# Encoder attention: softmax normalisation moved into the probability transpose through per-row diagonal matrices

A Trainium2 kernel in raw Bass, reviewed for correctness before it was run.

## The reference

~~~python
import numpy as np
import jax
import jax.numpy as jnp
def _softmax(x, axis=-1):
    return jax.nn.softmax(x, axis=axis)
def _gelu(x):
    return jax.nn.gelu(x, approximate=True)
def _silu(x):
    return jax.nn.silu(x)
def _sigmoid(x):
    return jax.nn.sigmoid(x)
def _layernorm(x, axis=-1, eps=1e-05):
    m = jnp.mean(x, axis=axis, keepdims=True)
    v = jnp.var(x, axis=axis, keepdims=True)
    return (x - m) / jnp.sqrt(v + eps)
def _scatter_add(tgt, idx, src, axis=0):
    return tgt.at[idx].add(src)
def _segment_sum(src, seg, n):
    return jax.ops.segment_sum(src, seg, n)
kernel_name = 'mk_lm_tower_d1_tok_ids1024_r4_3bb9a3'
def setup_inputs(seed: int=0):
    np.random.seed(seed)
    _w = jnp.asarray
    def _rec_inputs():
        import jax
        import jax.numpy as jnp
        _rk = jax.random.key(seed)
        x = jax.random.randint(jax.random.fold_in(_rk, 1), (8, 256), 0, 29991, jnp.int32)
        return x
    x = _rec_inputs()
    def _L0_tok_setup():
        import jax, jax.numpy as jnp
        import numpy as np
        import math
        B, S, D, H, L, F, V = (8, 125, 256, 16, 4, 1024, 7500)
        DK = D // H
        EPS = 1e-06
        def _layer_norm(x, a, b):
            mean = jnp.mean(x, axis=-1, keepdims=True)
            var = jnp.sum((x - mean) ** 2, axis=-1, keepdims=True) / (x.shape[-1] - 1)
            return a * (x - mean) / (jnp.sqrt(var) + EPS) + b
        def _pos_encoding(seq_len, d_model):
            pos = np.arange(seq_len, dtype=np.float32)[:, None]
            div = np.exp(np.arange(0, d_model, 2, dtype=np.float32) * -(math.log(10000.0) / d_model))
            pe = np.zeros((seq_len, d_model), dtype=np.float32)
            pe[:, 0::2] = np.sin(pos * div)
            pe[:, 1::2] = np.cos(pos * div)
            return jnp.asarray(pe)
        key = jax.random.key(seed)
        ks = jax.random.split(key, 12)
        s = 0.02
        return {'x': jax.random.randint(ks[0], (B, S), 0, V), 'emb': jax.random.normal(ks[1], (V, D), jnp.float32) * s, 'attn_w': jax.random.normal(ks[2], (L, 4, D, D), jnp.float32) * s, 'attn_b': jnp.zeros((L, 4, D), jnp.float32), 'ln_a': jnp.ones((L, 2, D), jnp.float32), 'ln_b': jnp.zeros((L, 2, D), jnp.float32), 'w1': jax.random.normal(ks[3], (L, D, F), jnp.float32) * s, 'b1': jnp.zeros((L, F), jnp.float32), 'w2': jax.random.normal(ks[4], (L, F, D), jnp.float32) * s, 'b2': jnp.zeros((L, D), jnp.float32), 'norm_a': jnp.ones((D,), jnp.float32), 'norm_b': jnp.zeros((D,), jnp.float32)}
    _L0_tok_all = _L0_tok_setup()
    _L0_tok_in = {k: v for k, v in _L0_tok_all.items() if k in ('emb', 'attn_w', 'attn_b', 'ln_a', 'ln_b', 'w1', 'b1', 'w2', 'b2', 'norm_a', 'norm_b')}
    del _L0_tok_all
    def _L0_attn_setup():
        import jax, jax.numpy as jnp
        import numpy as np
        HEADS = 16
        DIM_HEAD = 64
        SEG = 128
        P = 16
        def rmsnorm(x, g, eps=1e-06):
            var = jnp.mean(x * x, axis=-1, keepdims=True)
            return x * jax.lax.rsqrt(var + eps) * g
        key = jax.random.key(seed)
        ks = jax.random.split(key, 6)
        B, S, D = (2, 1024, 256)
        inner = HEADS * DIM_HEAD
        return {'x': jax.random.normal(ks[0], (B, S, D), jnp.float32), 'gamma': jnp.ones((D,), jnp.float32), 'w_qkv': jax.random.normal(ks[1], (D, inner * 3), jnp.float32) * D ** (-0.5), 'w_out': jax.random.normal(ks[2], (inner, D), jnp.float32) * inner ** (-0.5), 'pm_k': jax.random.normal(ks[3], (HEADS, P, DIM_HEAD), jnp.float32) * 0.02, 'pm_v': jax.random.normal(ks[4], (HEADS, P, DIM_HEAD), jnp.float32) * 0.02}
    _L0_attn_all = _L0_attn_setup()
    _L0_attn_in = {k: v for k, v in _L0_attn_all.items() if k in ('gamma', 'w_qkv', 'w_out', 'pm_k', 'pm_v')}
    del _L0_attn_all
    def _L0_ffn_setup():
        import math
        import jax, jax.numpy as jnp
        import numpy as np
        B, T, D, H, E, K, S = (4, 1024, 256, 512, 16, 2, 2)
        ROUTE_SCALE = 1.0
        def _swiglu(x, w1, w3, w2):
            return jax.nn.silu(x @ w1) * (x @ w3) @ w2
        key = jax.random.key(seed)
        ks = jax.random.split(key, 9)
        s = 0.02
        return {'x': jax.random.normal(ks[0], (B, T, D), jnp.float32), 'gate_w': jax.random.normal(ks[1], (D, E), jnp.float32) * s, 'gate_b': jnp.zeros((E,), jnp.float32), 'ew1': jax.random.normal(ks[2], (E, D, H), jnp.float32) * s, 'ew3': jax.random.normal(ks[3], (E, D, H), jnp.float32) * s, 'ew2': jax.random.normal(ks[4], (E, H, D), jnp.float32) * s, 'sw1': jax.random.normal(ks[5], (S, D, H), jnp.float32) * s, 'sw3': jax.random.normal(ks[6], (S, D, H), jnp.float32) * s, 'sw2': jax.random.normal(ks[7], (S, H, D), jnp.float32) * s}
    _L0_ffn_all = _L0_ffn_setup()
    _L0_ffn_in = {k: v for k, v in _L0_ffn_all.items() if k in ('gate_w', 'gate_b', 'ew1', 'ew3', 'ew2', 'sw1', 'sw3', 'sw2')}
    del _L0_ffn_all
    return {'x': x, 'L0_tok_emb': _L0_tok_in['emb'], 'L0_tok_attn_w': _L0_tok_in['attn_w'], 'L0_tok_attn_b': _L0_tok_in['attn_b'], 'L0_tok_ln_a': _L0_tok_in['ln_a'], 'L0_tok_ln_b': _L0_tok_in['ln_b'], 'L0_tok_w1': _L0_tok_in['w1'], 'L0_tok_b1': _L0_tok_in['b1'], 'L0_tok_w2': _L0_tok_in['w2'], 'L0_tok_b2': _L0_tok_in['b2'], 'L0_tok_norm_a': _L0_tok_in['norm_a'], 'L0_tok_norm_b': _L0_tok_in['norm_b'], 'L0_attn_gamma': _L0_attn_in['gamma'], 'L0_attn_w_qkv': _L0_attn_in['w_qkv'], 'L0_attn_w_out': _L0_attn_in['w_out'], 'L0_attn_pm_k': _L0_attn_in['pm_k'], 'L0_attn_pm_v': _L0_attn_in['pm_v'], 'L0_ffn_gate_w': _L0_ffn_in['gate_w'], 'L0_ffn_gate_b': _L0_ffn_in['gate_b'], 'L0_ffn_ew1': _L0_ffn_in['ew1'], 'L0_ffn_ew3': _L0_ffn_in['ew3'], 'L0_ffn_ew2': _L0_ffn_in['ew2'], 'L0_ffn_sw1': _L0_ffn_in['sw1'], 'L0_ffn_sw3': _L0_ffn_in['sw3'], 'L0_ffn_sw2': _L0_ffn_in['sw2']}
def reference(x, L0_tok_emb, L0_tok_attn_w, L0_tok_attn_b, L0_tok_ln_a, L0_tok_ln_b, L0_tok_w1, L0_tok_b1, L0_tok_w2, L0_tok_b2, L0_tok_norm_a, L0_tok_norm_b, L0_attn_gamma, L0_attn_w_qkv, L0_attn_w_out, L0_attn_pm_k, L0_attn_pm_v, L0_ffn_gate_w, L0_ffn_gate_b, L0_ffn_ew1, L0_ffn_ew3, L0_ffn_ew2, L0_ffn_sw1, L0_ffn_sw3, L0_ffn_sw2):
    import jax
    import jax.numpy as jnp
    def _L0_tok_ref(x, emb, attn_w, attn_b, ln_a, ln_b, w1, b1, w2, b2, norm_a, norm_b):
        import jax, jax.numpy as jnp
        import numpy as np
        import math
        B, S, D, H, L, F, V = (8, 125, 256, 16, 4, 1024, 7500)
        DK = D // H
        EPS = 1e-06
        def _layer_norm(x, a, b):
            mean = jnp.mean(x, axis=-1, keepdims=True)
            var = jnp.sum((x - mean) ** 2, axis=-1, keepdims=True) / (x.shape[-1] - 1)
            return a * (x - mean) / (jnp.sqrt(var) + EPS) + b
        def _pos_encoding(seq_len, d_model):
            pos = np.arange(seq_len, dtype=np.float32)[:, None]
            div = np.exp(np.arange(0, d_model, 2, dtype=np.float32) * -(math.log(10000.0) / d_model))
            pe = np.zeros((seq_len, d_model), dtype=np.float32)
            pe[:, 0::2] = np.sin(pos * div)
            pe[:, 1::2] = np.cos(pos * div)
            return jnp.asarray(pe)
        b, s = x.shape
        h = emb[x] + _pos_encoding(s, D)
        inv_sqrt_dk = 1.0 / math.sqrt(DK)
        for l in range(L):
            y = _layer_norm(h, ln_a[l, 0], ln_b[l, 0])
            qkv = jnp.einsum('bsd,tde->tbse', y, attn_w[l, :3]) + attn_b[l, :3][:, None, None, :]
            q, k, v = [t.reshape(b, s, H, DK).transpose(0, 2, 1, 3) for t in qkv]
            scores = jnp.einsum('bhqd,bhkd->bhqk', q, k) * inv_sqrt_dk
            p = jax.nn.softmax(scores, axis=-1)
            o = jnp.einsum('bhqk,bhkd->bhqd', p, v).transpose(0, 2, 1, 3).reshape(b, s, D)
            h = h + o @ attn_w[l, 3] + attn_b[l, 3]
            y = _layer_norm(h, ln_a[l, 1], ln_b[l, 1])
            h = h + jax.nn.relu(y @ w1[l] + b1[l]) @ w2[l] + b2[l]
        return _layer_norm(h, norm_a, norm_b)
    def _L0_attn_ref(x, gamma, w_qkv, w_out, pm_k, pm_v):
        import jax, jax.numpy as jnp
        import numpy as np
        HEADS = 16
        DIM_HEAD = 64
        SEG = 128
        P = 16
        def rmsnorm(x, g, eps=1e-06):
            var = jnp.mean(x * x, axis=-1, keepdims=True)
            return x * jax.lax.rsqrt(var + eps) * g
        B, S, D = x.shape
        pad = -S % SEG
        Sp = S + pad
        nw = Sp // SEG
        h = rmsnorm(x, gamma)
        qkv = h @ w_qkv
        q, k, v = jnp.split(qkv, 3, axis=-1)
        def fold(t):
            t = jnp.pad(t, ((0, 0), (0, pad), (0, 0)))
            t = t.reshape(B, nw, SEG, HEADS, DIM_HEAD)
            return t.transpose(0, 1, 3, 2, 4)
        q, k, v = (fold(q), fold(k), fold(v))
        pmk = jnp.broadcast_to(pm_k, (B, nw, HEADS, P, DIM_HEAD))
        pmv = jnp.broadcast_to(pm_v, (B, nw, HEADS, P, DIM_HEAD))
        k = jnp.concatenate([pmk, k], axis=3)
        v = jnp.concatenate([pmv, v], axis=3)
        scale = DIM_HEAD ** (-0.5)
        sim = jnp.einsum('bwhid,bwhjd->bwhij', q, k) * scale
        qi = jnp.arange(SEG)[:, None]
        kj = jnp.arange(SEG + P)[None, :] - P
        mask = (kj < 0) | (qi >= kj)
        sim = jnp.where(mask, sim, -jnp.inf)
        attn = jax.nn.softmax(sim, axis=-1)
        out = jnp.einsum('bwhij,bwhjd->bwhid', attn, v)
        out = out.transpose(0, 1, 3, 2, 4).reshape(B, Sp, HEADS * DIM_HEAD)
        out = out[:, :S]
        return out @ w_out
    def _L0_ffn_ref(x, gate_w, gate_b, ew1, ew3, ew2, sw1, sw3, sw2):
        import math
        import jax, jax.numpy as jnp
        import numpy as np
        B, T, D, H, E, K, S = (4, 1024, 256, 512, 16, 2, 2)
        ROUTE_SCALE = 1.0
        def _swiglu(x, w1, w3, w2):
            return jax.nn.silu(x @ w1) * (x @ w3) @ w2
        Bx, Tx, Dx = x.shape
        flat = x.reshape(-1, Dx)
        N = flat.shape[0]
        n_experts = gate_w.shape[1]
        logits = flat @ gate_w
        scores = jax.nn.softmax(logits.astype(jnp.float32), -1) + gate_b
        _, topi = jax.lax.top_k(scores, K)
        weights = jnp.take_along_axis(logits, topi, axis=-1) * ROUTE_SCALE
        weights = weights.astype(flat.dtype)
        capacity = math.ceil(N * K / n_experts * 1.25)
        def per_expert(gid, w1, w3, w2):
            match = topi == gid
            assigned = match.any(-1)
            w_tok = jnp.sum(jnp.where(match, weights, 0.0), -1)
            wm = jnp.where(assigned, w_tok, -jnp.inf)
            vals, idx = jax.lax.top_k(wm, capacity)
            valid = assigned[idx]
            xs = flat[idx]
            y = _swiglu(xs, w1, w3, w2) * jnp.where(valid, vals, 0.0)[:, None]
            return (idx, y)
        idxs, ys = jax.vmap(per_expert)(jnp.arange(n_experts), ew1, ew3, ew2)
        out = jnp.zeros_like(flat).at[idxs.reshape(-1)].add(ys.reshape(-1, Dx))
        shared = jax.vmap(lambda w1, w3, w2: _swiglu(flat, w1, w3, w2))(sw1, sw3, sw2)
        out = out + shared.mean(0)
        return out.reshape(Bx, Tx, Dx)
    h = _L0_tok_ref(x, L0_tok_emb, L0_tok_attn_w, L0_tok_attn_b, L0_tok_ln_a, L0_tok_ln_b, L0_tok_w1, L0_tok_b1, L0_tok_w2, L0_tok_b2, L0_tok_norm_a, L0_tok_norm_b)
    h = h + _L0_attn_ref(_layernorm(h, axis=-1), L0_attn_gamma, L0_attn_w_qkv, L0_attn_w_out, L0_attn_pm_k, L0_attn_pm_v)
    h = h + _L0_ffn_ref(_layernorm(h, axis=-1), L0_ffn_gate_w, L0_ffn_gate_b, L0_ffn_ew1, L0_ffn_ew3, L0_ffn_ew2, L0_ffn_sw1, L0_ffn_sw3, L0_ffn_sw2)
    return h
_drawn_inputs = setup_inputs
def setup_inputs(seed=0):
    import zlib
    import numpy as np
    out = dict(_drawn_inputs(seed))
    spreads = {'L0_tok_attn_b': (0.0, 0.1),
     'L0_tok_ln_a': (1.0, 0.2),
     'L0_tok_ln_b': (0.0, 0.1),
     'L0_tok_b1': (0.0, 0.1),
     'L0_tok_b2': (0.0, 0.1),
     'L0_tok_norm_a': (1.0, 0.2),
     'L0_tok_norm_b': (0.0, 0.1),
     'L0_attn_gamma': (1.0, 0.2),
     'L0_ffn_gate_b': (0.0, 0.8)}
    factors = {'L0_attn_pm_k': 8.0,
     'L0_attn_pm_v': 8.0,
     'L0_ffn_gate_w': 8.0,
     'L0_ffn_ew1': 8.0,
     'L0_ffn_ew3': 8.0,
     'L0_ffn_ew2': 8.0,
     'L0_ffn_sw1': 4.096,
     'L0_ffn_sw3': 3.998,
     'L0_ffn_sw2': 3.996}
    for name, (base, spread) in spreads.items():
        noise = np.random.default_rng([zlib.crc32(name.encode()), seed]).standard_normal(out[name].shape)
        drawn = base * np.exp(spread * noise) if base else spread * noise
        out[name] = jnp.asarray(drawn.astype(out[name].dtype))
    for name, factor in factors.items():
        out[name] = (out[name] * factor).astype(out[name].dtype)
    return out
~~~

## The kernel before

This version passed the check below.

Parts that the change does not touch are left out, as marked.

~~~python
import concourse.bass as bass
from concourse import mybir
from contextlib import ExitStack
import numpy as np
F32 = mybir.dt.float32
I32 = mybir.dt.int32
U32 = mybir.dt.uint32
ALU = mybir.AluOpType
ACT = mybir.ActivationFunctionType
AX = mybir.AxisListType
P = 128
B, S, D = 8, 256, 256
NT = S // P
KD = D // P
PAIRS = B // 2
L, H, DK, F, V = 4, 16, 16, 1024, 7500
FT = F // P
STRIP = 32 // DK
TOK_EPS = 1e-6
HEADS2, DH2, PM = 16, 64, 16
INNER = HEADS2 * DH2
CT = INNER // P
KEYS2 = PM + P
LN_EPS, RMS_EPS = 1e-5, 1e-6
E, TOPK, HID, SHARED = 16, 2, 512, 2
N = B * S
CAP = -(-(N * TOPK * 5) // (E * 4))
HT = HID // P
ROW = D + 1 + E
NEG = float(np.finfo(np.float32).min)
C_LNA, C_LNB, C_BQ, C_BK, C_B1, COLS = 0, 4, 8, 10, 12, 20
R_BV, R_BO, R_B2 = 0, 1, 2
class Tally:
# ... lines 34 to 38 left out
    def up(self, ins, by=1):
        ins.then_inc(self.sem, by)
        self.n += by
    def wait(self, eng, n=None, t=None):
        base = self.base if t is None else t * self.per
        eng.wait_ge(self.sem, base + self.credit + (self.n if n is None else n))
    def whole(self):
        assert self.n == self.per, (self.sem, self.n, self.per)
class SecondNorm:
# ... lines 48 to 65 left out
    def step(self, nc, dve, chain, held, h, normab, s, n):
        a = s % 2
        def stats_into(mvs):
            chain.wait(dve)
            chain.up(nc.vector.memset(held, 0.0))
            for i in range(NT):
                last = nc.vector.bn_stats(self.stats[a][:, i, :], h[:, s, i, :])
            chain.up(last)
            chain.wait(dve)
            chain.up(nc.vector.memset(held, 0.0))
            for i in range(NT):
# ... lines 77 to 80 left out
        if n == 1:
            dve.wait_ge(self.s_sd, 2 * s + 1)
            chain.up(nc.vector.tensor_scalar(self.den[a][:], self.sd[a][:], float((D / (D - 1)) ** 0.5), TOK_EPS, ALU.mult, ALU.add))
            chain.wait(dve)
            chain.up(nc.vector.reciprocal(self.rstd[a][:], self.den[a][:]))
            chain.wait(dve)
            for i in range(NT):
                last = nc.vector.tensor_scalar(h[:, s, i, :], h[:, s, i, :], self.mv[a][:, i, 0:1],
                                               self.rstd[a][:, i:i + 1], ALU.subtract, ALU.mult)
            chain.up(last)
        if n == 2:
            chain.wait(dve)
            chain.up(nc.vector.tensor_tensor(h[:, s], h[:, s], normab[:, 0:1, :].to_broadcast((P, NT, D)), ALU.mult))
            chain.wait(dve)
            chain.up(nc.vector.tensor_tensor(h[:, s], h[:, s], normab[:, 1:2, :].to_broadcast((P, NT, D)), ALU.add))
        if n == 3:
            chain.up(stats_into(self.mv2))
            chain.wait(dve)
            chain.up(nc.vector.tensor_scalar(self.den[a][:], self.mv2[a][:, :, 1], LN_EPS, RMS_EPS, ALU.add, ALU.mult))
            chain.wait(dve)
            nc.vector.tensor_tensor(self.den[a][:], self.den[a][:], self.mv2[a][:, :, 1], ALU.add).then_inc(self.s_var, 1)
        if n == 4:
# ... lines 103 to 107 left out
def embed_and_encoder(nc, io, h, ident, weights, wqkv, wout, norm, normab, gamma, pmk, mask, w_yT, w_qT0, w_kT0):
    JOBS = L * B
    GROUPS = 4
    ctx = ExitStack()
    with ctx:
        sb = lambda name, shape, dt=F32: ctx.enter_context(nc.sbuf_tensor(name, shape, dt))
        pb = lambda name, shape: ctx.enter_context(nc.psum_tensor(name, shape, F32))
        sem = lambda name: ctx.enter_context(nc.semaphore(name))
# ... lines 116 to 120 left out
        qmask = sb("qmask", [P, STRIP])
        half = sb("half", [P, NT])
        warm = sb("warm", [P, 1])
        expo = sb("e_expo", [P, 2, NT])
# ... lines 125 to 129 left out
        stats = [sb(f"stats{k}", [P, NT, 6]) for k in (1, 2)]
        mv = [sb(f"mv{k}", [P, NT, 2]) for k in (1, 2)]
        sd = [sb(f"sd{k}", [P, NT]) for k in (1, 2)]
        den = [sb(f"den{k}", [P, NT]) for k in (1, 2)]
        rstd = [sb(f"rstd{k}", [P, NT]) for k in (1, 2)]
        yn = [sb(f"yn{k}", [P, NT, D]) for k in (1, 2)]
        yT = [sb(f"yT{k}", [P, KD, S]) for k in (1, 2)]
        qm = [sb(f"qm{x}", [P, STRIP, KD, S]) for x in range(2)]
        kT = [sb(f"kT{x}", [P, KD, S]) for x in range(2)]
        v = [sb(f"v{x}", [P, NT, H // 2, 2, 2 * DK]) for x in range(2)]
        nmax = [sb(f"nmax{x}", [P, NT * H]) for x in range(2)]
        rsum = [sb(f"rsum{x}", [P, NT * H]) for x in range(2)]
        rinv = sb("rinv", [P, NT * H])
        probs = [sb(f"probs{i}", [P, 2, S]) for i in range(8)]
        pts = [sb(f"pts{i}", [P, 2, NT, P]) for i in range(8)]
        rb = sb("rb", [P, NT, H, DK])
        rT = sb("rT", [P, KD, S])
        oT = sb("oT", [P, KD, S])
        aT = sb("aT", [P, FT, S])
        scratch = sb("scratch", [P, 9])
        bank = [pb(f"bank{i}", [P, 512]) for i in range(8)]
        order = []
        SECOND = {(JOBS, 1): [("w", "q", 2), ("w", "q", 3), ("w", "k", 0)], (JOBS, 2): [("w", "k", 1)], (JOBS, 3): [("w", "k", 2)],
                  (JOBS + 1, 0): [("w", "k", 3)]}
        NEXT = {"yT": ("w", "yT", 0), "q": ("w", "q", 0), "k": ("w", "q", 1)}
        def ahead(j, name):
            return NEXT[name] if j == JOBS else (j, name)
        def use(u, b):
            if u[0] == "w" or 0 <= u[0] < JOBS:
                order.append((u, b))
        use((0, "yT"), 4), use((0, "q", 0), 7), use((0, "k", 0), 5), use((0, "q", 1), 6), use((0, "k", 1), 4)
        for j in range(JOBS + 2):
            for c in range(GROUPS):
                for n in range(4):
                    use((j, "S", 4 * c + n), n)
                jp, cp = divmod(GROUPS * j + c - 1, GROUPS)
                if c == 3:
                    use((j, "o"), 6)
                for n in range(4):
                    use((jp, "pt", 4 * cp + n), 4 + n % 2)
                if c == 0:
                    use((j, "v"), 7), use((j - 2, "down", 0), 0), use((j - 1, "rT"), 7)
                if c == 1:
                    use((j - 2, "down", 1), 7), use((j - 1, "wo"), 1 if j > 1 else 7), use(ahead(j + 1, "yT"), 7)
                if c == 2:
                    use(ahead(j + 1, "q"), 6), use((j - 1, "y2T"), 0), use(ahead(j + 1, "k"), 1), use((j - 1, "up", 0), 7)
                if c == 3:
                    use((j - 1, "up", 1), 7), use((j - 1, "up", 2), 0), use((j - 1, "up", 3), 7)
                for u in SECOND.get((j, c), ()):
                    use(u, {"q": (0, 0, 2, 3), "k": (4, 5, 2, 3)}[u[1]][u[2]])
        place = {u: (b, sum(x == b for _, x in order[:n])) for n, (u, b) in enumerate(order)}
        s_const = sem("s_const")
        s_w2, s_w2c = sem("s_w2"), sem("s_w2c")
        s_rest = sem("s_rest")
        s_idx = sem("s_idx")
        s_gather = [sem(f"s_gather{s}") for s in range(B)]
        s_first = sem("s_first_tile")
        s_h = sem("s_h")
        s_w = [sem(f"s_w{i}") for i in range(2)]
        s_wf = [sem(f"s_wf{i}") for i in range(2)]
        s_full = [sem(f"s_full{i}") for i in range(8)]
        s_free = [sem(f"s_free{i}") for i in range(8)]
        s_zero = sem("e_zero")
        s_max, s_rb, s_half, s_step = sem("max_ready"), sem("rb_ready"), sem("half_ready"), sem("dve_step")
        s_yn, s_var, s_sd = ([sem(f"{n}{k}_ready") for k in (1, 2)] for n in ("yn", "var", "sd"))
        NLOAD = 3
        def acquire(pe, u):
            b, n = place[u]
            pe.wait_ge(s_free[b], n + 1)
            return bank[b]
        def filled(ins, u):
            ins.then_inc(s_full[place[u][0]], 1)
        def take(eng, u):
            b, n = place[u]
            eng.wait_ge(s_full[b], n + 1)
            return bank[b]
# ... lines 206 to 211 left out
        buf = lambda j: (j // B) % 2
        block = ctx.enter_context(nc.Block(no_gpsimd_drain=True))
        @block.sync
        def _(sp):
            sp.dma_start(idx[:], io["idx"]).then_inc(s_idx, 16)
            sp.dma_start(pe_sb[:], io["pe"]).then_inc(s_const, 16)
            sp.dma_start(ident[:], io["ident"]).then_inc(s_const, 16)
            sp.dma_start(cols[0][:], io["cols"][0]).then_inc(s_w[0], 16)
            sp.wait_ge(s_gather[0], 16 * (NT - 1))
# ... lines 221 to 239 left out
        def _(pool):
            nc.gpsimd.memset(half[:], 0.5).then_inc(s_half, 1)
            nc.gpsimd.memset(expo[:, 0, :], 0.5).then_inc(s_half, 1)
            nc.gpsimd.memset(expo[:, 1, :], -0.5).then_inc(s_half, 1)
            pool.wait_ge(s_idx, 17)
            def gather(tiles):
# ... lines 246 to 248 left out
            gather(range(2 * NT))
            pool.wait_ge(s_half, 3)
            pool.wait_ge(s_const, 32)
            def root(k, j):
                pool.wait_ge(s_var[k - 1], j + 1)
                nc.gpsimd.tensor_tensor(sd[k - 1][:], mv[k - 1][:, :, 1], half[:], ALU.pow).then_inc(s_sd[k - 1], 1)
            def positions(s):
                pool.wait_ge(s_gather[s], 16 * NT)
# ... lines 257 to 276 left out
        def _(pe):
            pe.wait_ge(s_const, 32)
            def transposed(u, src, ready, n):
                g = acquire(pe, u)
                pe.wait_ge(ready, n)
                for k in range(KD):
                    for i in range(NT):
                        last = pe.transpose(g[:, k * S + i * P:k * S + i * P + P],
                                            src[:, i, k * P:(k + 1) * P], ident[:])
                filled(last, u)
            def y_T(j):
                if real(j):
                    transposed((j, "yT"), yn[0], s_yn[0], j + 1)
            def y2_T(j):
                if real(j):
                    transposed((j, "y2T"), yn[1], s_yn[1], j + 1)
            def r_T(j):
                if real(j):
                    transposed((j, "rT"), rb[:].rearrange("p i n d -> p i (n d)"), s_rb, j + 1)
            def feature_major(j, name, n):
                if not real(j):
                    return
                if name == "q":
                    evacuated(pe, (j, "yT"))
                    if j % B == 0:
                        pe.wait_ge(s_w[buf(j)], 16 * NLOAD * (j // (2 * B) + 1))
                g = acquire(pe, (j, name))
                for m in range(KD):
                    for k in range(KD):
                        last = pe.matmul(g[:, m * S:(m + 1) * S], wqkvo[buf(j)][:, n, k, m * P:(m + 1) * P],
                                         yT[0][:, k, :], start=(k == 0), stop=(k == KD - 1))
# ... lines 308 to 329 left out
            def project_out(j):
                if real(j):
                    evacuated(pe, (j, "o"))
                    token_major(j, "wo", oT, 3)
            def scores(j, c):
                if not real(j):
# ... lines 336 to 344 left out
                for odd in range(2):
                    for n in range(4):
                        r = slice(32 * n, 32 * n + 32)
                        last = pe.matmul(gs[n][:, odd * S:(odd + 1) * S], qm[j % 2][r, odd, ch, qt * P:(qt + 1) * P],
                                         kT[j % 2][r, ch, :], start=True, stop=True)
                        if odd:
                            filled(last, (j, "S", 4 * c + n))
            def turn_probs(j, c, n):
                if not real(j):
                    return
                g = acquire(pe, (j, "pt", 4 * c + n))
                evacuated(pe, (j, "S", 4 * c + n))
                p = probs[(4 * c + n) % 8]
                for x in range(2):
                    for kb in range(NT):
                        last = pe.transpose(g[:, (NT * x + kb) * P:(NT * x + kb + 1) * P], p[:, x, kb * P:(kb + 1) * P], ident[:])
                filled(last, (j, "pt", 4 * c + n))
            def pv(j, c):
                if not real(j):
                    return
                if c == 0:
                    acquire(pe, (j, "o"))
                    evacuated(pe, (j, "v"))
                for n in (2, 3):
                    evacuated(pe, (j, "pt", 4 * c + n))
                qt, ch = c // 2, c % 2
                for x in range(2):
                    for kb in range(NT):
                        for n in range(4):
                            out = bank[6][32 * n:32 * n + 32, ch * S + qt * P:ch * S + (qt + 1) * P]
                            last = pe.matmul(out, v[j % 2][:, kb, 4 * ch + n, x, :], pts[(4 * c + n) % 8][:, x, kb, :],
                                             start=(x == 0 and kb == 0), stop=(x == 1 and kb == NT - 1))
                if c == GROUPS - 1:
                    filled(last, (j, "o"))
            def ffn_up(j, i):
# ... lines 380 to 436 left out
            for j in range(JOBS + 2):
                for c in range(GROUPS):
# ... lines 439 to 442 left out
                    if c % 2:
                        for G in (GROUPS * j + c - 3, GROUPS * j + c - 2):
                            pv(*divmod(G, GROUPS))
                    turn_probs(jp, cp, 0)
                    turn_probs(jp, cp, 1)
                    if (j, c) == (0, 1):
                        idle(2, 1)
# ... lines 450 to 462 left out
                        feature_major(j + 1, "q", 0)
                        if j + 1 == JOBS:
                            second(NEXT["q"])
                        y2_T(j - 1)
                        feature_major(j + 1, "k", 1)
                        if j + 1 == JOBS:
                            second(NEXT["k"])
                    if c == 3:
                        ffn_up(j - 1, 1)
                        ffn_up(j - 1, 2)
                    turn_probs(jp, cp, 2)
                    turn_probs(jp, cp, 3)
                    if c == 0:
                        r_T(j - 1)
                    if c == 1:
                        y_T(j + 1)
                        if j + 1 == JOBS:
                            second(NEXT["yT"])
                    if c in (1, 2):
                        for u in SECOND.get((j, c), ()):
                            second(u)
                    if c == 2:
                        ffn_up(j - 1, 0)
                    if c == 3:
                        ffn_up(j - 1, 3)
        @block.scalar
        def _(act):
# ... lines 490 to 500 left out
            def exps(j, c, n):
                if not real(j):
                    return
                u = 4 * c + n
                act.wait_ge(s_max, 16 * j + u + 1)
                g = bank[place[j, "S", u][0]]
                for x in range(2):
                    col = (c // 2) * H + 8 * (c % 2) + 2 * n + x
                    last = nc.scalar.activation(probs[u % 8][:, x, :], g[:, x * S:(x + 1) * S], ACT.Exp,
                                                bias=nmax[j % 2][:, col:col + 1], accum_out=rsum[j % 2][:, col:col + 1])
                release(last, (j, "S", u))
            def copy_pt(j, c, n):
                if not real(j):
                    return
                u = (j, "pt", 4 * c + n)
                g = take(act, u)
                release(nc.scalar.activation(pts[(4 * c + n) % 8][:], g[:].rearrange("p (x k s) -> p x k s", x=2, k=NT), ACT.Copy), u)
            def r_out(j):
                if not real(j):
                    return
                g = take(act, (j, "rT"))
                release(nc.scalar.activation(rT[:], g[:], ACT.Copy), (j, "rT"))
            def relu(j, i):
                if not real(j):
                    return
                g = take(act, (j, "up", i))
                for m in range(2):
                    f = 2 * i + m
                    last = nc.scalar.activation(aT[:, f, :], g[:, m * S:(m + 1) * S], ACT.Relu,
                                                bias=cols[buf(j)][:, C_B1 + f:C_B1 + f + 1])
                release(last, (j, "up", i))
            def first_k_out(m):
                g = take(act, (0, "k", m))
                release(nc.scalar.activation(kT[0][:, m, :], g[:, m * S:(m + 1) * S], ACT.Identity,
# ... lines 535 to 543 left out
            def second_out(u):
# ... lines 545 to 548 left out
                if n == "yT":
                    act.wait_ge(s_w2c, 64)
                    for k in range(KD):
                        last = nc.scalar.activation(w_yT[:, k, :], g[:, k * S:(k + 1) * S], ACT.Copy, scale=gamma[:, k:k + 1])
                else:
                    last = nc.scalar.activation(w_qT0[:, 2 * i:2 * i + 2, :], g[:].rearrange("p (x s) -> p x s", x=2),
                                                ACT.Copy, scale=float(DH2 ** -0.5))
                release(last, u)
            early = lambda j, c: c != 2 and GROUPS * j + c <= GROUPS
            act.wait_ge(s_half, 1)
            nc.scalar.activation(warm[:], half[:, 0:1], ACT.Exp)
            y_out(0, "yT", 0)
            first_k_out(0)
            for j in range(JOBS + 2):
                for c in range(GROUPS):
                    jp, cp = divmod(GROUPS * j + c - 1, GROUPS)
                    if c == 1:
                        r_out(j - 1)
                    if c == 2:
                        y_out(j + 1, "yT", 0)
                        if j + 1 == JOBS:
                            second_out(NEXT["yT"])
                    if c == 3:
                        relu(j - 1, 0)
                    for n in range(4):
                        exps(j, c, n)
                        if (j, c, n) == (0, 0, 0):
                            first_k_out(1)
                        if n == 2 and c == 2 or n == 1 and early(j, c):
                            copy_pt(jp, cp, 1)
                        if n == 2 and c == 2:
                            y_out(j - 1, "y2T", 1)
                    if c != 2 and not early(j, c):
                        copy_pt(jp, cp, 1)
                    if c == 2:
                        k_out(j + 1)
                        if j + 1 == JOBS:
                            second_out(NEXT["k"])
                    if c == 3:
                        relu(j - 1, 2)
                    copy_pt(jp, cp, 3)
                    for u in SECOND.get((j, c), ()):
                        second_out(u)
        @block.vector
        def _(dve):
            for i in range(8):
                nc.vector.memset(scratch[:, i:i + 1], 0.0).then_inc(s_free[i], 1)
            step = Tally(s_step, 0)
            nc.vector.memset(v[0][:], 0.0).then_inc(s_zero, 1)
            dve.wait_ge(s_idx, 16)
            step.up(nc.vector.tensor_scalar(idxn[:], idx[:], 0.0, float(V), ALU.is_lt, ALU.mult))
            step.wait(dve)
            step.up(nc.vector.tensor_tensor(idxf[:], idx[:], idxn[:], ALU.add))
            step.wait(dve)
            nc.vector.tensor_scalar(idxu[:], idxf[:], 0.0, float(V - 1), ALU.max, ALU.min).then_inc(s_idx, 1)
            step.up(nc.vector.memset(v[1][:], 0.0))
            dve.wait_ge(s_const, 32)
            def after_held():
                step.wait(dve)
                step.up(nc.vector.memset(scratch[:, 8:], 0.0))
            def positions(s):
                dve.wait_ge(s_gather[s], 16 * NT)
                step.up(nc.vector.tensor_tensor(h[:, s], h[:, s], pe_sb[:], ALU.add))
            def stats_of(k, j):
                if not real(j):
                    return
                if k == 1 and 2 <= j < B:
                    dve.wait_ge(s_h, j - 1)
                after_held()
                for i in range(NT):
# ... lines 619 to 635 left out
            def normalise(k, j):
# ... lines 637 to 639 left out
                step.up(nc.vector.tensor_scalar(den[k - 1][:], sd[k - 1][:], float((D / (D - 1)) ** 0.5), TOK_EPS, ALU.mult, ALU.add))
                step.wait(dve)
                step.up(nc.vector.reciprocal(rstd[k - 1][:], den[k - 1][:]))
                step.wait(dve)
                for i in range(NT):
                    last = nc.vector.tensor_scalar(yn[k - 1][:, i, :], h[:, j % B, i, :], mv[k - 1][:, i, 0:1],
# ... lines 646 to 659 left out
            def first_q_out(m):
# ... lines 661 to 663 left out
                for x in range(STRIP):
                    last = nc.vector.tensor_scalar(qm[0][:, x, m, :], g[:, m * S:(m + 1) * S],
                                                   cols[0][:, C_BQ + m:C_BQ + m + 1], qmask[:, x:x + 1],
                                                   ALU.add, ALU.mult)
                release(last, (0, "q", m))
            def v_out(j):
# ... lines 670 to 673 left out
                g = take(dve, (j, "v"))
                gv = g[:].rearrange("p (i n x d) -> p i n x d", i=NT, x=2, d=DK)
                bv = rows[buf(j)][:, R_BV, :].rearrange("p (n x d) -> p n x d", x=2, d=DK)
                for i in range(NT):
                    for x in range(2):
                        last = nc.vector.tensor_tensor(v[j % 2][:, i, :, x, x * DK:(x + 1) * DK], gv[:, i, :, x, :],
                                                       bv[:, :, x, :], ALU.add)
                release(last, (j, "v"))
            def row_max(j, c, n):
                if not real(j):
                    return
                g = take(dve, (j, "S", 4 * c + n))
                col = (c // 2) * H + 8 * (c % 2) + 2 * n
                nc.vector.tensor_reduce(nmax[j % 2][:, col:col + 2], g[:].rearrange("p (x s) -> p x s", x=2),
                                        AX.X, ALU.max, negate=True).then_inc(s_max, 1)
            def copy_pt(j, c, n):
                if not real(j):
                    return
                u = (j, "pt", 4 * c + n)
                g = take(dve, u)
                release(nc.vector.tensor_copy(pts[(4 * c + n) % 8][:], g[:].rearrange("p (x k s) -> p x k s", x=2, k=NT)), u)
            def recips(j):
                if not real(j):
                    return
                evacuated(dve, (j, "S", 15))
                step.up(nc.vector.reciprocal(rinv[:], rsum[j % 2][:]))
                step.wait(dve)
                nc.vector.tensor_copy(rb[:], rinv[:].rearrange("p (i n x) -> p i n x", i=NT, x=1)
                                      .to_broadcast((P, NT, H, DK))).then_inc(s_rb, 1)
            def o_norm(j):
                if not real(j):
                    return
                evacuated(dve, (j, "rT"))
                g = take(dve, (j, "o"))
                release(nc.vector.tensor_tensor(oT[:].rearrange("p k s -> p (k s)"), g[:],
                                                rT[:].rearrange("p k s -> p (k s)"), ALU.mult), (j, "o"))
            def bias(j, row):
                if not real(j):
                    return
                step.wait(dve)
                step.up(nc.vector.tensor_tensor(h[:, j % B], h[:, j % B],
                                                rows[buf(j)][:, row:row + 1, :].to_broadcast((P, NT, D)), ALU.add))
            def attended(j):
                if not real(j):
                    return
                step.wait(dve)
                g = take(dve, (j, "wo"))
                release(nc.vector.tensor_tensor(h[:, j % B], h[:, j % B], g[:].rearrange("p (i d) -> p i d", i=NT), ALU.add), (j, "wo"))
                evacuated(dve, (j, "wo"))
            def fed_forward(j, i):
                if not real(j):
                    return
                u = (j, "down", i)
                g = take(dve, u)
                release(nc.vector.tensor_tensor(h[:, j % B, i, :], h[:, j % B, i, :], g[:, 0:D], ALU.add), u)
# ... lines 729 to 742 left out
            def second_q_out(u):
                i = u[2]
                g = take(dve, u)
                release(nc.vector.tensor_scalar(w_qT0[:, 2 * i:2 * i + 2, :], g[:].rearrange("p (x s) -> p x s", x=2),
                                                float(DH2 ** -0.5), None, ALU.mult), u)
            def second_k_out(i):
                u = ("w", "k", i)
                g = take(dve, u)
                release(nc.vector.tensor_copy(w_kT0[:, 2 * i:2 * i + 2, :, PM:],
                                              g[:].rearrange("p (x w s) -> p x w s", x=2, w=2)), u)
            first_stats()
            normalise(1, 0)
            positions(1)
            stats_of(1, 1)
            first_q_out(0)
            first_q_out(1)
            for j in range(JOBS + 2):
                for c in range(GROUPS):
                    jp, cp = divmod(GROUPS * j + c - 1, GROUPS)
                    if c == 0:
                        recips(j - 1)
                    row_max(j, c, 0)
                    row_max(j, c, 1)
                    if c == 1:
                        o_norm(j - 1)
                    if c == 2:
                        normalise(2, j - 1)
                    row_max(j, c, 2)
                    row_max(j, c, 3)
                    copy_pt(jp, cp, 0)
                    if c == 0:
                        v_out(j)
                        if j > 0:
                            stats_of(1, j + 1)
                        fed_forward(j - 2, 0)
                    if c == 1:
                        fed_forward(j - 2, 1)
                        attended(j - 1)
                    if c == 2:
                        q_out(j + 1)
                        if j + 1 == JOBS:
                            second_q_out(NEXT["q"])
                    if c == 3:
                        relu(j - 1, 1)
                    copy_pt(jp, cp, 2)
                    if c == 1:
                        stats_of(2, j - 1)
                    if c == 0:
                        normalise(1, j + 1)
                        bias(j - 1, R_BO)
                    if c == 2:
                        if real(j - 1):
                            dve.wait_ge(s_yn[1], j)
                        bias(j - 1, R_B2)
                    if c == 3:
                        relu(j - 1, 3)
                    if 0 <= GROUPS * (j - JOBS + 4) + c < 5:
                        second_norm(0, GROUPS * (j - JOBS + 4) + c)
                    if 0 <= GROUPS * (j - JOBS + 3) + c - 1 < 4:
                        second_norm(1, GROUPS * (j - JOBS + 3) + c - 1)
                    if (j, c) == (JOBS - 1, 0):
                        for w in range(NT):
# ... lines 805 to 811 left out
def attention_and_shared(nc, io, h, ident, weights, wqkv, wout, norm, normab, gamma, pmk, mask, w_yT, w_qT0, w_kT0,
                         loads, XS, half_of, sem, block):
    T16 = B * NT
    GR = 4 * B
    UP = SHARED * HT
    HALF = UP // 2
    SLOTS = 2 * UP + 4 * NT
    STEPS = 32
    EARLY = 13
    LAST_X, LAST_LG = EARLY + 3, EARLY + 4
    KEYS_AT = EARLY + 7
    SEARCH_AT = KEYS_AT + 1
    RANK_AT = SEARCH_AT + STEPS
    ctx = ExitStack()
    with ctx:
        sb = lambda name, shape, dt=F32: ctx.enter_context(nc.sbuf_tensor(name, shape, dt))
# ... lines 828 to 888 left out
        bank = [ctx.enter_context(nc.psum_tensor(f"w_bank{i}", [P, 512], F32)) for i in range(8)]
# ... lines 890 to 901 left out
        for s in range(B + 1):
            for c in range(4 if seq(s) else 2):
                G = 4 * s + c
# ... lines 905 to 1036 left out
        def _(pe):
# ... lines 1038 to 1138 left out
            def up(u):
# ... lines 1140 to 1147 left out
                filled(last, u)
            def down(t, a, i, part):
                u = ("down", t, a)
                if i == 0 and part == 0:
# ... lines 1152 to 1165 left out
            for s in range(B + 1):
                for c in range(4 if seq(s) else 2):
                    G = 4 * s + c
# ... lines 1169 to 1208 left out
            def selection(q):
# ... lines 1210 to 1217 left out
                if SEARCH_AT <= q < RANK_AT:
                    pe.wait_ge(s_cnt, q - SEARCH_AT + 1)
                    pe.matmul(sps[:, 0:1], same[:], cnt[:], start=True, stop=True).then_inc(s_tot, 1)
                n = q - RANK_AT
                if n == 0:
                    pe.wait_ge(s_tail, 1)
                    pe.matmul(sps[:, 0:1], same[:], cnt[:], start=True, stop=True).then_inc(s_off, 1)
                if n in (2, 5):
                    pe.wait_ge(s_tail, 2 if n == 2 else 3)
                    pe.matmul(sps[:, 0:2], before[:], tot[:], start=True, stop=True)
                    pe.matmul(sps[:, 2:3], same[:], tot[:, 0:1], start=True, stop=True).then_inc(s_off, 1)
                if n == 7:
                    pe.wait_ge(s_tail, 4)
# ... lines 1231 to 1247 left out
        def _(act):
            def exps(G, j):
                if G >= GR:
                    return
                act.wait_ge(s_max, 4 * G + j + 1)
                g = bank[place["S", G, j][0]]
                for x in range(2):
# ... lines 1255 to 1325 left out
            for s in range(B + 1):
                for c in range(4 if seq(s) else 2):
                    G = 4 * s + c
# ... lines 1329 to 1376 left out
        def _(dve):
# ... lines 1378 to 1386 left out
            def do(ins):
                step.up(ins)
                step.wait(dve)
            def mask_max(G, j):
                if G >= GR:
# ... lines 1392 to 1395 left out
                col = 4 * (j // 2) + j % 2
                nc.vector.tensor_reduce(nmax[G % 2][:, col:col + 3:2], gv, AX.X, ALU.max, negate=True).then_inc(s_max, 1)
            def copy_pt(G):
                if not 0 <= G < GR:
# ... lines 1400 to 1403 left out
            def norm_probs(G):
# ... lines 1405 to 1409 left out
                nc.vector.tensor_tensor(probs[a][:], probs[a][:], rinv[a][:].rearrange("p (e n) -> p e n", e=1)
                                        .to_broadcast((P, KEYS2, 8)), ALU.mult).then_inc(s_probs, 1)
            def normalise(s, n):
                if seq(s):
# ... lines 1414 to 1485 left out
            for s in range(B + 1):
                for c in range(4 if seq(s) else 2):
                    G = 4 * s + c
# ... lines 1489 to 1610 left out
class ExpertLoads:
# ... lines 1612 to 1618 left out
    def up(self, sp, e):
        sp.dma_start(self.we[e % 2][:, 0:4 * HID], self.io["experts"][e, :, 0:4 * HID]).then_inc(self.s_up[e % 2], 16)
    def down(self, sp, e):
        sp.dma_start(self.we[e % 2][:, 4 * HID:], self.io["experts"][e, :, 4 * HID:]).then_inc(self.s_down[e % 2], 16)
    def places(self, sp, e):
# ... lines 1624 to 1628 left out
def experts(nc, io, ident, loads, half_of, sem, block, bank_left, last_bank):
    ctx = ExitStack()
    RT = -(-CAP // P)
    FULL = CAP // P
    REST = CAP - FULL * P
    assert REST == 64
    with ctx:
        sb = lambda name, shape, dt=F32: ctx.enter_context(nc.sbuf_tensor(name, shape, dt))
# ... lines 1637 to 1649 left out
        bank = [ctx.enter_context(nc.psum_tensor(f"e_bank{i}", [P, 512], F32)) for i in range(8)]
# ... lines 1651 to 1722 left out
        def _(pe):
# ... lines 1724 to 1732 left out
            def up(e, i):
# ... lines 1734 to 1743 left out
                filled(last, u)
            def down(e):
                a = e % 2
                pe.wait_ge(loads.s_down[a], 16 * (e // 2 + 1))
# ... lines 1748 to 1794 left out
        def _(dve):
# ... lines 1796 to 1798 left out
            def rows_out(e):
# ... lines 1800 to 1806 left out
                step.up(nc.vector.tensor_scalar(tokf[:, FULL:RT], rows[a][:, FULL:RT, D], 2.0, half_of[:, 0:1], ALU.mult, ALU.add))
                step.wait(dve)
                nc.vector.tensor_copy(tok[e % 3][:], tokf[:]).then_inc(s_tok, 1)
            def up_out(e, m):
# ... lines 1811 to 1814 left out
            def add(e):
                w = wcol[e % 3]
                for i in range(FULL):
                    dve.wait_ge(s_down, FULL * e + i + 1)
                    dve.wait_ge(s_old[i], 16 * (e + 1))
                    nc.vector.scalar_tensor_tensor(out=sums[:, i, :], in0=bank[6 + i][:, 0:D], scalar=w[:, i:i + 1],
                                                   in1=sums[:, i, :], op0=ALU.mult, op1=ALU.add).then_inc(s_new, 1)
                dve.wait_ge(s_rest, e + 1)
                dve.wait_ge(s_old[FULL], 16 * (e + 1))
                nc.vector.scalar_tensor_tensor(out=rest[:], in0=bank[6][:, D:D + D // 2], scalar=w[:, FULL:RT],
                                               in1=rest[:], op0=ALU.mult, op1=ALU.add).then_inc(s_new, 1)
            rows_out(0)
            for e in range(E):
# ... lines 1828 to 1835 left out
def build(nc, io):
    XS = nc.dram_tensor("expert_rows", [E * CAP, ROW], F32).ap()
    with ExitStack() as ctx:
        sb = lambda name, shape, dt=F32: ctx.enter_context(nc.sbuf_tensor(name, shape, dt))
        sem = lambda name: ctx.enter_context(nc.semaphore(name))
# ... lines 1841 to 1905 left out
OUT = ((B * S, D), "float32")
def declare(nc, arrays):
    io = {k: nc.dram_tensor(f"in_{k}", a.shape, mybir.dt.from_np(a.dtype), kind="ExternalInput").ap()
          for k, a in arrays.items()}
    io["out"] = nc.dram_tensor("out_0", OUT[0], F32, kind="ExternalOutput").ap()
# ... lines 1911 to 1920 left out
~~~

## The change

The encoder's softmax denominators used to be broadcast, transposed and copied out so that they could scale the attention output of each job. The new version folds 1/rowsum into the step that turns the probabilities: each transpose becomes a matmul whose moving operand is a diagonal matrix of reciprocals. VectorE builds those diagonals half a score group at a time into a ring of eight buffers. This removes the `rT` PSUM use, the ScalarE copy and two SBUF tensors, and the output step becomes a plain copy.

~~~diff
--- before.py
+++ after.py
@@ -138,13 +138,12 @@
         kT = [sb(f"kT{x}", [P, KD, S]) for x in range(2)]
         v = [sb(f"v{x}", [P, NT, H // 2, 2, 2 * DK]) for x in range(2)]
         nmax = [sb(f"nmax{x}", [P, NT * H]) for x in range(2)]
         rsum = [sb(f"rsum{x}", [P, NT * H]) for x in range(2)]
-        rinv = sb("rinv", [P, NT * H])
+        rinv = sb("rinv", [P, 4])
+        diag = [sb(f"diag{i}", [P, 2, P]) for i in range(8)]
         probs = [sb(f"probs{i}", [P, 2, S]) for i in range(8)]
         pts = [sb(f"pts{i}", [P, 2, NT, P]) for i in range(8)]
-        rb = sb("rb", [P, NT, H, DK])
-        rT = sb("rT", [P, KD, S])
         oT = sb("oT", [P, KD, S])
         aT = sb("aT", [P, FT, S])
         scratch = sb("scratch", [P, 9])
         bank = [pb(f"bank{i}", [P, 512]) for i in range(8)]
@@ -167,9 +166,9 @@
                     use((j, "o"), 6)
                 for n in range(4):
                     use((jp, "pt", 4 * cp + n), 4 + n % 2)
                 if c == 0:
-                    use((j, "v"), 7), use((j - 2, "down", 0), 0), use((j - 1, "rT"), 7)
+                    use((j, "v"), 7), use((j - 2, "down", 0), 0)
                 if c == 1:
                     use((j - 2, "down", 1), 7), use((j - 1, "wo"), 1 if j > 1 else 7), use(ahead(j + 1, "yT"), 7)
                 if c == 2:
                     use(ahead(j + 1, "q"), 6), use((j - 1, "y2T"), 0), use(ahead(j + 1, "k"), 1), use((j - 1, "up", 0), 7)
@@ -189,9 +188,9 @@
         s_wf = [sem(f"s_wf{i}") for i in range(2)]
         s_full = [sem(f"s_full{i}") for i in range(8)]
         s_free = [sem(f"s_free{i}") for i in range(8)]
         s_zero = sem("e_zero")
-        s_max, s_rb, s_half, s_step = sem("max_ready"), sem("rb_ready"), sem("half_ready"), sem("dve_step")
+        s_max, s_diag, s_half, s_step = sem("max_ready"), sem("diag_ready"), sem("half_ready"), sem("dve_step")
         s_yn, s_var, s_sd = ([sem(f"{n}{k}_ready") for k in (1, 2)] for n in ("yn", "var", "sd"))
         NLOAD = 3
         def acquire(pe, u):
             b, n = place[u]
@@ -289,11 +288,8 @@
                     transposed((j, "yT"), yn[0], s_yn[0], j + 1)
             def y2_T(j):
                 if real(j):
                     transposed((j, "y2T"), yn[1], s_yn[1], j + 1)
-            def r_T(j):
-                if real(j):
-                    transposed((j, "rT"), rb[:].rearrange("p i n d -> p i (n d)"), s_rb, j + 1)
             def feature_major(j, name, n):
                 if not real(j):
                     return
                 if name == "q":
@@ -353,12 +349,14 @@
                 if not real(j):
                     return
                 g = acquire(pe, (j, "pt", 4 * c + n))
                 evacuated(pe, (j, "S", 4 * c + n))
-                p = probs[(4 * c + n) % 8]
+                pe.wait_ge(s_diag, 8 * j + 2 * c + n // 2 + 1)
+                p, r = probs[(4 * c + n) % 8], diag[(4 * c + n) % 8]
                 for x in range(2):
                     for kb in range(NT):
-                        last = pe.transpose(g[:, (NT * x + kb) * P:(NT * x + kb + 1) * P], p[:, x, kb * P:(kb + 1) * P], ident[:])
+                        last = pe.matmul(g[:, (NT * x + kb) * P:(NT * x + kb + 1) * P], p[:, x, kb * P:(kb + 1) * P], r[:, x, :],
+                                         start=True, stop=True)
                 filled(last, (j, "pt", 4 * c + n))
             def pv(j, c):
                 if not real(j):
                     return
@@ -471,10 +469,8 @@
                         ffn_up(j - 1, 1)
                         ffn_up(j - 1, 2)
                     turn_probs(jp, cp, 2)
                     turn_probs(jp, cp, 3)
-                    if c == 0:
-                        r_T(j - 1)
                     if c == 1:
                         y_T(j + 1)
                         if j + 1 == JOBS:
                             second(NEXT["yT"])
@@ -514,13 +510,8 @@
                     return
                 u = (j, "pt", 4 * c + n)
                 g = take(act, u)
                 release(nc.scalar.activation(pts[(4 * c + n) % 8][:], g[:].rearrange("p (x k s) -> p x k s", x=2, k=NT), ACT.Copy), u)
-            def r_out(j):
-                if not real(j):
-                    return
-                g = take(act, (j, "rT"))
-                release(nc.scalar.activation(rT[:], g[:], ACT.Copy), (j, "rT"))
             def relu(j, i):
                 if not real(j):
                     return
                 g = take(act, (j, "up", i))
@@ -561,10 +552,8 @@
             first_k_out(0)
             for j in range(JOBS + 2):
                 for c in range(GROUPS):
                     jp, cp = divmod(GROUPS * j + c - 1, GROUPS)
-                    if c == 1:
-                        r_out(j - 1)
                     if c == 2:
                         y_out(j + 1, "yT", 0)
                         if j + 1 == JOBS:
                             second_out(NEXT["yT"])
@@ -602,8 +591,9 @@
             step.wait(dve)
             nc.vector.tensor_scalar(idxu[:], idxf[:], 0.0, float(V - 1), ALU.max, ALU.min).then_inc(s_idx, 1)
             step.up(nc.vector.memset(v[1][:], 0.0))
             dve.wait_ge(s_const, 32)
+            ident_x = ident[:].rearrange("p (x s) -> p x s", x=1).to_broadcast((P, 2, P))
             def after_held():
                 step.wait(dve)
                 step.up(nc.vector.memset(scratch[:, 8:], 0.0))
             def positions(s):
@@ -691,23 +681,30 @@
                     return
                 u = (j, "pt", 4 * c + n)
                 g = take(dve, u)
                 release(nc.vector.tensor_copy(pts[(4 * c + n) % 8][:], g[:].rearrange("p (x k s) -> p x k s", x=2, k=NT)), u)
-            def recips(j):
-                if not real(j):
-                    return
-                evacuated(dve, (j, "S", 15))
-                step.up(nc.vector.reciprocal(rinv[:], rsum[j % 2][:]))
+            def inverse(j, c, half):
+                if not real(j):
+                    return
+                u = 4 * c + 2 * half
+                col = (c // 2) * H + 8 * (c % 2) + 4 * half
+                for n in range(2):
+                    evacuated(dve, (j, "S", u + n))
+                    if 4 * GROUPS * j + u + n >= 8:
+                        jo, uo = divmod(4 * GROUPS * j + u + n - 8, 4 * GROUPS)
+                        take(dve, (jo, "pt", uo))
                 step.wait(dve)
-                nc.vector.tensor_copy(rb[:], rinv[:].rearrange("p (i n x) -> p i n x", i=NT, x=1)
-                                      .to_broadcast((P, NT, H, DK))).then_inc(s_rb, 1)
+                step.up(nc.vector.reciprocal(rinv[:], rsum[j % 2][:, col:col + 4]))
+                step.wait(dve)
+                for n in range(2):
+                    last = nc.vector.tensor_tensor(diag[(u + n) % 8][:], ident_x, rinv[:, 2 * n:2 * n + 2]
+                                                   .rearrange("p (x s) -> p x s", s=1).to_broadcast((P, 2, P)), ALU.mult)
+                last.then_inc(s_diag, 1)
             def o_norm(j):
                 if not real(j):
                     return
-                evacuated(dve, (j, "rT"))
                 g = take(dve, (j, "o"))
-                release(nc.vector.tensor_tensor(oT[:].rearrange("p k s -> p (k s)"), g[:],
-                                                rT[:].rearrange("p k s -> p (k s)"), ALU.mult), (j, "o"))
+                release(nc.vector.tensor_copy(oT[:].rearrange("p k s -> p (k s)"), g[:]), (j, "o"))
             def bias(j, row):
                 if not real(j):
                     return
                 step.wait(dve)
@@ -758,10 +755,8 @@
             first_q_out(1)
             for j in range(JOBS + 2):
                 for c in range(GROUPS):
                     jp, cp = divmod(GROUPS * j + c - 1, GROUPS)
-                    if c == 0:
-                        recips(j - 1)
                     row_max(j, c, 0)
                     row_max(j, c, 1)
                     if c == 1:
                         o_norm(j - 1)
@@ -769,14 +764,19 @@
                         normalise(2, j - 1)
                     row_max(j, c, 2)
                     row_max(j, c, 3)
                     copy_pt(jp, cp, 0)
+                    if c != 2:
+                        inverse(jp, cp, 1)
                     if c == 0:
                         v_out(j)
                         if j > 0:
                             stats_of(1, j + 1)
+                        inverse(j, 0, 0)
                         fed_forward(j - 2, 0)
                     if c == 1:
+                        inverse(j, 1, 0)
+                        inverse(j, 1, 1)
                         fed_forward(j - 2, 1)
                         attended(j - 1)
                     if c == 2:
                         q_out(j + 1)
@@ -784,8 +784,10 @@
                             second_q_out(NEXT["q"])
                     if c == 3:
                         relu(j - 1, 1)
                     copy_pt(jp, cp, 2)
+                    if c >= 2:
+                        inverse(j, c, 0)
                     if c == 1:
                         stats_of(2, j - 1)
                     if c == 0:
                         normalise(1, j + 1)
~~~

## The check

The check is the build for the chip, then a run in the instruction-level simulator with its race detector on. The run must end, and the outputs must be finite and agree with the reference within bounds. The ways it can end:

A. it passes
B. a data race: two accesses to the same memory (SBUF, PSUM or DRAM) that nothing orders, a PSUM bank conflict among them
C. a semaphore race: a wait that different increments can meet, or an increment or clear that is not ordered with a wait and can change what the wait sees
D. deadlock or hang: instructions wait on each other for ever, whether the build finds the cycle, the simulator stops, or the run times out
E. NaN or inf turns up in an output or on the way
F. wrong values: finite, but they differ from the reference by more than the check allows
G. a read of memory that was never written or still holds another tile's data, or an access out of bounds
H. the build refuses the kernel: no space, an operand or instruction that the hardware rules do not allow, or a check of the builder such as low-precision accumulation
I. the chip stops the program with an error

## The review, before the run

**Algebra and indices.** `pe.matmul(g, p[:, x, kb], r[:, x, :])` gives p[q,key]·diag[q,q'], which is the scaled transpose. `inverse` reads `rsum[:, col:col+4]` with col = (c//2)·16 + 8(c%2) + 4·half. Local column 2n+x equals the `2*n + x` that `exps` writes. The row sum is at least about 1, so the reciprocal is finite. All eight diagonals are written in full before use, and each 128-column output is its own start/stop group.

**`s_diag` counts.** VectorE's calls run as follows:
- step 0: (j-1,3,1), (j,0,0)
- step 1: (j,0,1), (j,1,0), (j,1,1)
- step 2: (j,2,0)
- step 3: (j,2,1), (j,3,0)

That is strictly ascending with eight increments per job, so `8*j + 2*c + n//2 + 1` is exact.

**Deadlock.** `turn_probs(jp,cp,0/1)` needs a half issued one step earlier. `turn_probs(jp,cp,2/3)` needs one issued that step right after `copy_pt(jp,cp,0)`, or earlier. Of the same step, the current-step halves need only `exps`, which depend on row maxima already issued; the pt eight units back, where they take one, is filled by PE in an earlier step. The early ScalarE `copy_pt` at (0,1) needs `s_diag` ≥ 1, raised at (0,0). No cycle appears.

**`diag` ring.** The PE read follows `s_diag`. The rewrite waits with `take(dve, (jo, "pt", uo))` on the matmul eight units back. For (j,1,1) that is pt(j-1,14/15), filled in PE step (j,0). Safe.

**`rsum`.** `evacuated(dve, (j, "S", u + n))` orders ScalarE's accumulator outputs before the reciprocal. The rewrite two jobs later follows `s_max`, after the read has been waited for.

**Bank 7.** `rT` leaves both `order` and the PE program, so the remaining places still match. `oT` is rewritten only after `take` of "o", which PE fills after the previous `wo`.

**Space.** `diag` adds 8192 B per partition. `rb`, `rT` and most of `rinv` give back about 4200 B, a net of about 3.9 KiB. The full allocation is not shown. My estimate fits, without much slack.

**`rinv`, the weakest place.** It is now one [P,4] buffer for every half. The reciprocal is counted in `step`, but the two `tensor_tensor` reads signal only `last.then_inc(s_diag, 1)`. The next call's opening `step.wait(dve)` therefore covers the previous reciprocal, not those reads.

Most successive pairs are ordered some other way:
- A `copy_pt` between them takes a pt whose matmul waited for that `s_diag`; this covers (2,0)→(2,1), (2,1)→(3,0) and (1,1)→(2,0).
- `stats_of` or `normalise` puts a later counted VectorE instruction in between.

At c == 1 nothing stands between `inverse(jp, cp, 1)`, `inverse(j, 1, 0)` and `inverse(j, 1, 1)`. At j=0 units 4 and 5 do not even take a pt. Score evacuations do not depend on the preceding half's diagonals. Where a pt is taken, it is eight units back, four halves earlier.

So reciprocal (0,1,0) overwrites `rinv` while only program order separates it from the reads of (0,0,1). In-order hardware would probably read the right bytes, so the question is whether the detector accepts program order on one engine.

The Trainium skill (VectorE: DVE Perf Modes) says the drain between VectorE instructions is not a data-visibility fence. It measured only read-after-write.

The kernel itself guards same-engine reuse elsewhere. `dve.wait_ge(s_yn[1], j)` stands before `bias(j - 1, R_B2)` only because `normalise` read `h` on the same engine. The eight initial memsets use eight separate `scratch` columns, and the ninth column's memsets are counted and waited for. That points to a strict detector.

**Numerics.** Normalising before the value product only reorders fp32 rounding.

Chances: A 0.40, B 0.47, C 0.01, D 0.03, E 0.01, F 0.02, G 0.01, H 0.04, I 0.01

Forecast: B

## The result

The version failed with a data race.

~~~text
RaceCondition: Single-core race (core 0)
WRITE(rinv) without proper synchronization with prior op READ(rinv) which is DVE instruction #60, but this WRITE is only synchronized with DVE instructions through #59.
Prior Instruction I-13001 : DVE TensorTensor wait:S[dve_step]>=22 out=[dt.float32@diag2_set:[[256, 128], [1, 256]]] in=[dt.float32@ident_set:[[128, 128], [0, 2], [1, 128]], dt.float32@rinv_set:[[4, 128], [1, 2], [0, 128]]] op=AluOpType.mult 
Current Instruction I-13006 : DVE Reciprocal wait:S[dve_step]>=22 out=[dt.float32@rinv_set:[[4, 128], [1, 4]]] in=[dt.float32@rsum0_set+8:[[32, 128], [1, 4]]]  update:S[dve_step]++1
~~~

## The repair

A later version passed the same check. Against the failing version:

~~~diff
--- before.py
+++ after.py
@@ -686,19 +686,20 @@
                 if not real(j):
                     return
                 u = 4 * c + 2 * half
                 col = (c // 2) * H + 8 * (c % 2) + 4 * half
                 for n in range(2):
                     evacuated(dve, (j, "S", u + n))
                     if 4 * GROUPS * j + u + n >= 8:
                         jo, uo = divmod(4 * GROUPS * j + u + n - 8, 4 * GROUPS)
                         take(dve, (jo, "pt", uo))
-                step.wait(dve)
+                if 8 * j + 2 * c + half > 0:
+                    dve.wait_ge(s_diag, 8 * j + 2 * c + half)
                 step.up(nc.vector.reciprocal(rinv[:], rsum[j % 2][:, col:col + 4]))
                 step.wait(dve)
                 for n in range(2):
                     last = nc.vector.tensor_tensor(diag[(u + n) % 8][:], ident_x, rinv[:, 2 * n:2 * n + 2]
                                                    .rearrange("p (x s) -> p x s", s=1).to_broadcast((P, 2, P)), ALU.mult)
                 last.then_inc(s_diag, 1)
             def o_norm(j):
                 if not real(j):
                     return
~~~

## Why

**The fault.** All halves now share one buffer, `rinv = sb("rinv", [P, 4])`. Each call of `inverse` writes it with a reciprocal and reads it with two `tensor_tensor` products. Only the reciprocal is counted in `step`. The products signal only through `last.then_inc(s_diag, 1)`. The opening `step.wait(dve)` of the next call therefore waits for the previous reciprocal, and nothing in it waits for the products that still read `rinv`.

**Placing the message.**
- The prior instruction writes `diag2_set` and reads `rinv_set` from its start, so it is the n = 0 product of a half with u % 8 == 2.
- The current reciprocal reads `rsum0_set+8`. The column formula `(c // 2) * H + 8 * (c % 2) + 4 * half` gives 8 only for c = 1, half = 0, and `rsum0` means an even job.
- The half just before (j,1,0) is (j,0,1), with u = 2, which matches `diag2`.
- Instruction #60 must belong to job 0. By job 2 VectorE has issued at least 2 × (16 row maxima + 8 reciprocals + 16 products) = 80 instructions.

At (0,1) the code runs `inverse(jp, cp, 1)`, which is `inverse(0, 0, 1)`, and then `inverse(j, 1, 0)` directly. The first call's reciprocal raises `dve_step` to 22, and its products wait for 22. No `step.up` follows, so the next reciprocal also waits only for `dve_step` >= 22. That matches "only synchronized with DVE instructions through #59", with #59 as the reciprocal and #60 as the first product.

The other waits of `inverse(0, 1, 0)` do not help. `evacuated(dve, (j, "S", u + n))` waits for score units 4 and 5 (banks 0 and 1), whose release does not depend on the diagonals. The `take` of a `pt` is skipped because 4 + n < 8.

The pair before it, (0,0,0) to (0,0,1), is ordered: `normalise(1, j + 1)` puts later counted VectorE instructions in between. That fits the first report falling at (0,1).

**The repair.** Two lines remove the fault:

`if 8 * j + 2 * c + half > 0:`
`dve.wait_ge(s_diag, 8 * j + 2 * c + half)`

Halves are issued in ascending order, eight per job and one increment each. The value is therefore exactly the number of earlier halves, and the wait ends when the preceding half's second product has completed. The first product carries no increment of its own. The passing run shows that the check accepts the later instruction's completion for it. The guard only skips the very first call, which has nothing to wait for.

This is a real completion wait between the last reader and the next writer, so it cures the race rather than silencing the check. It also covers (j,1,0) to (j,1,1), which has the same gap; the failing run stopped before reaching it.

The removed opening `step.wait(dve)` was not needed. The reciprocal reads `rsum`, which `evacuated` orders, and the second `step.wait(dve)` still orders the reciprocal before its products.

**Not settled.** The run shows one report only. Whether a `step.up` placed on the last product would pass as well is not run.

## On a chip

Nothing shown settles whether the chip would go wrong: the Trainium skill (VectorE: DVE Perf Modes) says the drain between VectorE instructions is no data-visibility fence, but what it measured stale is a read after a write, while this is a write after a read. If the four-element reciprocal did land before the preceding products had streamed `rinv`, some diagonals would carry another half's reciprocals and the scaled probabilities would be silently wrong.

## The review in hindsight

The review named the cause and the exact pair: "reciprocal (0,1,0) overwrites `rinv` while only program order separates it from the reads of (0,0,1)". The deciding step was to ask what the opening `step.wait(dve)` covers once the products signal only `s_diag`, and then to look for something between each two successive halves. Reading the kernel's own guards, such as `dve.wait_ge(s_yn[1], j)` before `bias(j - 1, R_B2)`, as evidence that program order on one engine is not accepted turned the suspicion into the forecast.

One flaw is in the list of safe pairs: "`stats_of` or `normalise` puts a later counted VectorE instruction in between". For (j-1,3,1) to (j,0,0) that rests on `stats_of(1, j + 1)`. At j = JOBS - 1 its argument is JOBS, where `if not real(j): return` leaves at once, and no other counted instruction is visible between the two calls. That pair needed a check at the last job (not run; the repair's wait covers it too).

## What to carry to other kernels

When a change makes a small scratch buffer shared by successive calls, find its last reader and check that the next writer waits for that reader's completion. Here the check accepted the completion of a later VectorE instruction in its place; the increment of a later nop or DMA, with no covering wait or drain before it, is no such signal. A wait for the producer's own increment says nothing about readers issued after it that signal a different semaphore. Program order on VectorE did not satisfy the race detector for this write after a read, so look first for places where two calls stand back to back with no other counted instruction between them.
